# A change to a kernel

A Trainium2 kernel in raw Bass. Each change is traced through the code before it is run; then its result is given, and at the end why.

## The inputs

From the reference program:

~~~python
kernel_name = 'mk_sandwich_d1_jaxref_r8_62fee7'
~~~

The reference program's inputs, by name, type and shape:

~~~text
L0_attn_x: float32 [32, 256, 128]
L0_attn_Wq: float32 [128, 1024]
L0_attn_Wk: float32 [128, 1024]
L0_attn_Wv: float32 [128, 1024]
L0_attn_Wo: float32 [1024, 128]
L0_attn_Wf: float32 [128, 16]
L0_attn_bf: float32 [16]
L0_attn_Wg: float32 [128, 1024]
L0_attn_qnw: float32 [1024]
L0_attn_knw: float32 [1024]
L0_attn_onw: float32 [64]
L0_attn_kconv_w: float32 [1024, 4]
L0_attn_vconv_w: float32 [1024, 4]
L0_ffn_n1_w: float32 [128]
L0_ffn_n2_w: float32 [128]
L0_ffn_wq: float32 [128, 128]
L0_ffn_wk: float32 [128, 128]
L0_ffn_wv: float32 [128, 128]
L0_ffn_wo: float32 [128, 128]
L0_ffn_qn_w: float32 [8]
L0_ffn_kn_w: float32 [8]
L0_ffn_gate_w: float32 [4, 128]
L0_ffn_e0_up: float32 [256, 128]
L0_ffn_e0_down: float32 [128, 256]
L0_ffn_e1_w1: float32 [256, 128]
L0_ffn_e1_w2: float32 [256, 128]
L0_ffn_e1_down: float32 [128, 256]
L0_ffn_e2_l1: float32 [256, 128]
L0_ffn_e2_l2: float32 [256, 256]
L0_ffn_e2_l3: float32 [256, 256]
L0_ffn_e2_l4: float32 [128, 256]
L0_ffn_e3_down: float32 [128, 128]
L0_ffn_e3_up: float32 [256, 128]
L0_ffn_e3_out: float32 [128, 256]
~~~

## The kernel

This version passes the check below. Parts that the changes do not touch are left out, as marked.

~~~python
from contextlib import ExitStack
import numpy as np
import concourse.bass as bass
from concourse import mybir
F32 = mybir.dt.float32
F16 = mybir.dt.float16
I32 = mybir.dt.int32
BF16 = mybir.dt.bfloat16
ALU = mybir.AluOpType
ACT = mybir.ActivationFunctionType
X = mybir.AxisListType.X
P = 128
D = 128
T = 256
TT = T // P
H, DH = 16, 64
C = H * DH
CT = C // P
TAPS = 4
HB, DB = 16, 8
SLOT = 32
NE = 4
HID = 256
MUTE = 32
PAIRS = H // 2
HALF = 512
# ... lines 27 to 35 left out
SERIES = [1.0 / (2 * k + 1) for k in range(8, 0, -1)]
WORK = ([("A", "k00"), ("A", "k01"), ("A", "k10"), ("A", "k11"), ("B", "kpT"), ("B", "qpT")]
        + [("A", n) for n in ("kT0", "qT0", "kT1", "qT1", "kT2", "qT2", "kT3", "qT3")]
        + [("B", "oB0"), ("B", "oB1"), ("B", "aT"), ("E", "down0"), ("E", "down1"), ("B", "wo0"), ("B", "wo1"),
# ... lines 40 to 46 stand in the diff
BLOCKS_AHEAD = {"X": 2, "A": 1, "B": 0, "E": -1}
class Segment:
    def __init__(self, n, offset):
        self.n, self.offset = n, offset
    def of(self, signal, n):
        return self.offset[signal.block] * signal.per + n
    def at(self, block, signal, n):
        return self.offset[block] * signal.per + n
class Signal:
    def __init__(self, sem, block, per):
        self.sem, self.block, self.per = sem, block, per
class Ring:
    def __init__(self, size, uses, segments):
        self.size, self.at, n = size, {}, 0
        self.names = [name for _, name in uses]
        for seg in segments:
# ... lines 63 to 66 left out
    def place(self, seg, name):
        n = self.at[seg.n, name]
        return n % self.size, n // self.size
def build(nc, x_in, w, out):
    NB = x_in.shape[0]
    periods = range(-BLOCKS_AHEAD["X"], NB - BLOCKS_AHEAD["E"])
    segments = [Segment(n, {block: i + ahead for block, ahead in BLOCKS_AHEAD.items() if 0 <= i + ahead < NB})
                for n, i in enumerate(periods)]
    with ExitStack() as ctx:
# ... lines 76 to 81 left out
        def signal(name, block, per):
            return Signal(sem(name), block, per)
        work_banks = [psum(f"work{i}", [P, HALF]) for i in range(2)]
        score_banks = [psum(f"scores{i}", [P, 2, HALF]) for i in range(2)]
# ... lines 86 to 88 left out
        identb = sb("identb", [P, P], BF16)
        mask = sb("mask", [P, P], BF16)
        tri = sb("tri", [P, T])
        before = sb("before", [P, TT, NE, NE])
# ... lines 93 to 106 left out
        up0, up1, up2, l1 = (sb(n, [P, 2, HID], F16) for n in ("e0_upT", "e1_w1T", "e1_w2T", "e2_l1T"))
        l2, l3 = (sb(n, [P, 2, 2, HID], F16) for n in ("e2_l2T", "e2_l3T"))
        e3d = sb("e3_downT", [P, 2, D], F16)
        e3u = sb("e3_upT", [P, 2, HID], F16)
# ... lines 111 to 126 left out
        k_turned = pair(region(3))
        q_turned = [channels(o_sb[:].rearrange("p t h d -> p t (h d)")[:, a, 0:C].bitcast(F16)) for a in range(2)]
# ... lines 129 to 137 left out
        probs = [sb(f"probs{i}", [P, 2, 3 * P]) for i in range(2)]
# ... lines 139 to 141 left out
        k2 = sb("k2", [P, 2, CT, T], F16)
        q2 = sb("q2", [P, 2, CT, T], F16)
# ... lines 144 to 173 left out
        qTb = sb("qTb", [P, 4, 4, T], F16)
# ... lines 175 to 189 left out
        h0, h1 = (hid01[:, 2 * i * T:2 * (i + 1) * T].bitcast(F16).rearrange("p (a c t) -> p a c t", a=2, c=2)
                  for i in range(2))
        outT_b = region(2)[:, 0:1024].rearrange("p (g t) -> p g t", g=4)
        h2a, h2b, h3b = (sb(f"hid{i}", [P, 2, 2, T], F16) for i in range(3))
        h2c = h2a
        h3a = sb("h3a", [P, 2, 1, T], F16)
# ... lines 196 to 223 left out
        q_summed = signal("q_summed", "A", 4)
        k_summed = signal("k_summed", "A", 4)
        qk_scale = signal("qk_scale", "A", 2 + ROOT_STEPS)
# ... lines 227 to 232 stand in the diff
        o_normed = signal("o_normed", "A", TT)
        y_ready = signal("y_ready", "A", TT)
        o_stats = signal("o_stats", "B", 4)
# ... lines 236 to 247 left out
        h1_hi, h1_lo = signal("h1_hi", "B", 1), signal("h1_lo", "B", 1)
# ... lines 249 to 251 left out
        qk_summed = signal("qk_summed", "B", 1)
        b_scale = signal("b_scale", "B", 1 + ROOT_STEPS)
        qk_normed = signal("qk_normed", "B", 1)
# ... lines 255 to 261 stand in the diff
        x2_head = signal("x2_head", "B", 1)
        x2_squared = signal("x2_squared", "B", 1)
        x2_summed = signal("x2_summed", "B", 1)
# ... lines 265 to 283 left out
        score_ring = Ring(2, SCORES, segments)
        probs_ring = Ring(2, ATTENTION, segments)
        scores_ready = [sem(f"scores_ready{i}") for i in range(2)]
        scores_read = [sem(f"scores_read{i}") for i in range(2)]
        probs_used = [sem(f"probs_used{i}") for i in range(2)]
        work_filled = [sem(f"work_filled{i}") for i in range(4)] + scores_ready
        work_freed = [sem(f"work_freed{i}") for i in range(4)] + scores_read
# ... lines 291 to 293 left out
        def place(seg, name):
            ring = ring_of(name)
            slot, before_it = ring.place(seg, name)
            return slot + {id(work): 0, id(spare): 2, id(score_ring): 4}[id(ring)], before_it
# ... lines 298 to 300 left out
        def used(seg, name):
            slot, before_it = place(seg, name)
            return work_freed[slot], before_it + 1
        def wait_used(eng, seg, names):
            latest = {}
            for name in names:
                latest[place(seg, name)[0]] = name
            for name in latest.values():
                eng.wait_ge(*used(seg, name))
# ... lines 310 to 312 left out
        def run(engine, *stages):
            for seg in segments:
                for block, stage in stages:
                    if block in seg.offset:
                        stage(seg)
# ... lines 318 to 327 left out
        at = [0]
# ... lines 329 to 343 left out
        at[0] = max(at[0], 2048)
# ... lines 345 to 368 left out
        def _(sp):
# ... lines 370 to 383 left out
                sp.wait_ge(x1_ready.sem, seg.at("A", x1_ready, 0))
                sp.dma_start(x_keep[:], tokens_of(x_in, b)).then_inc(x_copied.sem, 16)
            def move_cum(seg):
# ... lines 387 to 395 left out
                for i, at_row in enumerate(decay_rows):
                    sp.dma_start(q2[at_row:at_row + 3, i], src[i]).then_inc(decay_loaded.sem, 16)
                    sp.dma_start(k2[at_row + 3:at_row + 6, i], src[i]).then_inc(decay_loaded.sem, 16)
            def stack_unit(seg, name, turned, u, done, nat_of_hi, cross_of_hi, nat_of_lo, cross_of_lo):
# ... lines 400 to 402 left out
                for dst in nat_of_hi:
                    sp.dma_start(dst[lower, 0, cs], turned_hi[lower, cs]).then_inc(done[u].sem, 16)
                    sp.dma_start(dst[upper, 1, cs], turned_hi[upper, cs]).then_inc(done[u].sem, 16)
                for dst in cross_of_hi:
                    sp.dma_start(dst[upper, 0, cs], turned_hi[lower, cs]).then_inc(done[u].sem, 16)
                    sp.dma_start(dst[lower, 1, cs], turned_hi[upper, cs]).then_inc(done[u].sem, 16)
                sp.wait_ge(*used(seg, name))
                for dst in nat_of_lo:
                    sp.dma_start(dst[lower, 0, cs], turned_lo[lower, cs]).then_inc(done[u].sem, 16)
                    sp.dma_start(dst[upper, 1, cs], turned_lo[upper, cs]).then_inc(done[u].sem, 16)
                for dst in cross_of_lo:
                    sp.dma_start(dst[upper, 0, cs], turned_lo[lower, cs]).then_inc(done[u].sem, 16)
                    sp.dma_start(dst[lower, 1, cs], turned_lo[upper, cs]).then_inc(done[u].sem, 16)
            def stack_k(seg, u):
                stack_unit(seg, f"kT{u}", k_turned, u, k_stacked, (k1, k2), (), (), (k1,))
# ... lines 418 to 423 left out
                sp.dma_start(tokens_of(out, b), x1_keep[:]).then_inc(out_stored.sem, 16)
            run(sp, ("X", load_x), ("A", load_residual), ("A", stack), ("E", store), ("X", move_cum))
            sp.wait_ge(out_stored.sem, 16 * NB)
# ... lines 427 to 433 stand in the diff
            def step(ins):
                steps[0] += 1
                ins.then_inc(pool_init, 1)
                pool.wait_ge(pool_init, steps[0])
            step(pool.memset(ident[:], 1.0))
            step(pool.affine_select(out=ident[:], in_=ident[:], compare_op=ALU.is_equal, fill=0.0, base=0,
                                    pattern=[[-1, P]], channel_multiplier=1))
            step(pool.tensor_copy(ident16[:], ident[:]))
            step(pool.tensor_copy(identb[:], ident[:]))
            step(pool.memset(tri[:], 1.0))
            step(pool.affine_select(out=tri[:], in_=tri[:], compare_op=ALU.is_ge, fill=0.0, base=0,
                                    pattern=[[1, T]], channel_multiplier=-1))
            step(pool.memset(mask[:], 0.0))
            step(pool.affine_select(out=mask[:], in_=mask[:], compare_op=ALU.is_ge, fill=MASKED, base=0,
                                    pattern=[[1, P]], channel_multiplier=-1))
            step(pool.memset(before[:], 1.0))
            step(pool.affine_select(out=before[:], in_=before[:], compare_op=ALU.is_gt, fill=0.0, base=0,
                                    pattern=[[0, TT], [1, NE], [-1, NE]], channel_multiplier=0))
# ... lines 452 to 472 left out
            def rsqrt(seg, done, n, dst, src, name, tmp):
                cols = src.shape[-1]
                pool.tensor_tensor(tmp, src, eps[name][:, 0:cols], ALU.add).then_inc(done.sem, 1)
                pool.wait_ge(done.sem, seg.of(done, n))
                pool.tensor_tensor(dst, tmp, mhalf[:, 0:cols], ALU.pow).then_inc(done.sem, 1)
# ... lines 478 to 480 left out
            def square_k(t, half):
                def stage(seg):
                    lo = half * HALF
                    pool.wait_ge(*used(seg, f"k{t}{half}"))
                    pool.tensor_tensor(ksq[:, t, lo:lo + HALF], ks[:, t, lo:lo + HALF], ks[:, t, lo:lo + HALF],
                                       ALU.mult).then_inc(k_squared.sem, 1)
# ... lines 487 to 492 stand in the diff
                if part == 0:
                    pool.wait_ge(q_normed.sem, seg.of(q_normed, 2))
                    pool.wait_ge(*used(seg, "qT3"))
                pool.wait_ge(o_copied.sem, seg.of(o_copied, end))
                num = o_sb[:, :, hh, 0:DH]
                pool.tensor_tensor(osq.rearrange("p t (h d) -> p t h d", d=DH)[:, :, hh, :], num, num, ALU.mult)\
                    .then_inc(o_squared.sem, 1)
            def norm_o(seg):
# ... lines 501 to 527 left out
            def stack_unit(seg, name, turned, u, done, nat_of_hi, cross_of_hi, nat_of_lo, cross_of_lo):
# ... lines 529 to 531 left out
                for dst in nat_of_hi:
                    pool.dma_start(dst[lower, 0, cs], turned_hi[lower, cs]).then_inc(done[u].sem, 16)
                    pool.dma_start(dst[upper, 1, cs], turned_hi[upper, cs]).then_inc(done[u].sem, 16)
                for dst in cross_of_hi:
                    pool.dma_start(dst[upper, 0, cs], turned_hi[lower, cs]).then_inc(done[u].sem, 16)
                    pool.dma_start(dst[lower, 1, cs], turned_hi[upper, cs]).then_inc(done[u].sem, 16)
                pool.wait_ge(*used(seg, name))
                for dst in nat_of_lo:
                    pool.dma_start(dst[lower, 0, cs], turned_lo[lower, cs]).then_inc(done[u].sem, 16)
                    pool.dma_start(dst[upper, 1, cs], turned_lo[upper, cs]).then_inc(done[u].sem, 16)
                for dst in cross_of_lo:
                    pool.dma_start(dst[upper, 0, cs], turned_lo[lower, cs]).then_inc(done[u].sem, 16)
                    pool.dma_start(dst[lower, 1, cs], turned_lo[upper, cs]).then_inc(done[u].sem, 16)
            def stack_q(seg, u):
                stack_unit(seg, f"qT{u}", q_turned, u, q_stacked, (q2,), (q1,), (q1,), ())
            def square_x2(seg):
# ... lines 548 to 552 left out
            def route(seg):
# ... lines 554 to 556 left out
            def rstd_f(seg):
                pool.wait_ge(f_stats.sem, seg.of(f_stats, 4))
                rsqrt(seg, f_rstd, 1, rs_x[:], mv_f[:, :, 1], "ln", t_x[:])
            run(pool, square_k(0, 0), ("B", rstd_o), ("B", rstd_b), square_k(0, 1), square_k(1, 0), ("B", square_b),
# ... lines 561 to 568 stand in the diff
            def filled(seg, name):
                bank, slot, n = work_of(seg, name)
                act.wait_ge(work_filled[slot], n + 1)
                return bank, slot
            def project_q(name):
                def stage(seg):
                    t, lo = int(name[1]), int(name[2]) * HALF
                    bank, slot = filled(seg, name)
                    if name == "q00":
                        act.wait_ge(o_summed.sem, seg.of(o_summed, 0))
                    act.activation(qsq[:, t, lo:lo + HALF], bank[:], ACT.Square).then_inc(q_squared.sem, 1)
                    act.activation(qs[:, t, lo:lo + HALF], bank[:], ACT.Copy).then_inc(work_freed[slot], 1)
                return "A", stage
            def tanh_kg_of(name):
                def stage(seg):
                    n = KG_UNITS.index(name)
                    bank, slot = filled(seg, name)
                    if n >= 2:
                        act.wait_ge(*used(seg, KG_UNITS[n - 2]))
                    else:
                        act.wait_ge(*used(segments[seg.n - 1], V_UNITS[n + 2]))
                    act.activation(tanh_a[:, n % 2, :], bank[:], ACT.Tanh, scale=0.5).then_inc(tanh_kg.sem, 1)
                return "A", stage
            def tanh_of_v(seg, n):
                bank, _ = filled(seg, V_UNITS[n])
                if n >= 2:
                    act.wait_ge(*used(seg, V_UNITS[n - 2]))
# ... lines 596 to 629 left out
                exps(seg, "A", steps)
            def copy_outT_b(seg, half):
                act.wait_ge(*multiplied(seg, f"B{4 * half + 3}"))
                act.activation(outT_b[:, 2 * half:2 * half + 2, :].rearrange("p g t -> p (g t)"), out_banks[half][:],
                               ACT.Copy).then_inc(outT_b_ready.sem, 1)
            def keep(seg):
                act.wait_ge(out_stored.sem, seg.at("B", out_stored, 0))
                act.wait_ge(x1_ready.sem, seg.at("B", x1_ready, 1))
# ... lines 638 to 640 left out
                act.wait_ge(f_norm.sem, seg.at("B", f_norm, 0))
# ... lines 642 to 645 left out
            def copy_qkv(t):
                def stage(seg):
                    bank, slot = filled(seg, f"qkv{t}")
                    if t == 0:
                        act.wait_ge(k_lo.sem, seg.of(k_lo, 0))
                        act.wait_ge(q_lo.sem, seg.of(q_lo, 0))
                    act.activation(qk[:, t].rearrange("p a h d -> p (a h d)"), bank[:, 0:2 * D], ACT.Copy)\
                       .then_inc(qk_copied.sem, 1)
                    act.activation(vb[:, t, :, 0:DB], bank[:, 2 * D:3 * D].rearrange("p (h d) -> p h d", d=DB),
                                   ACT.Copy).then_inc(work_freed[slot], 1)
                return "B", stage
            def fetch_exp(seg):
# ... lines 658 to 660 left out
            def turned_pads(seg, name):
                bank, slot = filled(seg, name)
                return bank[:].bitcast(F16).rearrange("p (j t) -> p j t", j=4), slot
            def copy_first_k(seg):
                kturned, _ = turned_pads(seg, "kpT")
                act.activation(kTb[:, 0], kturned[:, 0], ACT.Copy).then_inc(k_spread.sem, 1)
            def copy_first_q(seg):
                qturned, _ = turned_pads(seg, "qpT")
                for r in range(4):
                    rows = slice(r * SLOT, (r + 1) * SLOT)
                    act.activation(qTb[rows, 0, r, :], qturned[rows, 0], ACT.Copy).then_inc(q_spread.sem, 1)
            def copy_other_pads(seg):
                kturned, kslot = turned_pads(seg, "kpT")
# ... lines 674 to 685 stand in the diff
            def copy_xfT(seg):
                bank, _ = filled(seg, "xfT")
                act.activation(xfT[:, 0], bank[:, 0:T], ACT.Copy).then_inc(xfT_hi.sem, 1)
# ... lines 689 to 695 stand in the diff
                if n >= 2:
                    act.wait_ge(hid_lo.sem, seg.of(hid_lo, LO_PARTS.index(gelus[n - 2]) + 1))
                act.activation(gelu32[n % 2][:, 0:cols], bank[:, 0:cols], ACT.Gelu).then_inc(hid_hi.sem, 1)
                act.activation(dst[:, 0].rearrange("p c t -> p (c t)"), bank[:, 0:cols], ACT.Gelu)\
                   .then_inc(work_freed[slot], 1)
            def tanh_e1(seg):
                bank, slot = filled(seg, "e1a")
                act.wait_ge(qk_summed.sem, seg.of(qk_summed, 1))
                act.activation(tanh_b[:], bank[:], ACT.Tanh, scale=0.5).then_inc(tanh_b_ready.sem, 1)
            def hi_e1(seg):
                act.wait_ge(*used(seg, "e1b"))
                act.activation(h1[:, 0].rearrange("p c t -> p (c t)"), tanh_b[:], ACT.Copy).then_inc(h1_hi.sem, 1)
            def turned_y(seg):
                for n, name in enumerate(("yTa", "yTb")):
                    slot = score_ring.place(seg, name)[0]
                    filled(seg, name)
                    act.activation(yT[0][:, 4 * n:4 * n + 4, :].rearrange("p c t -> p (c t)"),
                                   score_banks[slot][:].rearrange("p i t -> p (i t)"), ACT.Copy).then_inc(hi_a.sem, 1)
            def v_unit(n):
                return "X", lambda s: tanh_of_v(s, n)
            def gelu_of(name, dst):
                return "E", lambda s: gelu(s, name, dst)
            def turn(name, dst, *units):
                return "A", lambda s: turned(s, name, dst, units)
            def attend_b(*pairs):
                return "B", lambda s: exps(s, "B", pairs)
# ... lines 722 to 732 stand in the diff
                attend_a(4), tanh_kg_of("g10"), tanh_kg_of("g11"), attend_a(5), ("X", copy_xT), attend_a(6),
                ("X", gate), ("B", copy_xfT), attend_a(7), ("B", tanh_e1), ("B", route), ("B", hi_e1), ("B", keep),
                v_unit(0), v_unit(1), v_unit(2), v_unit(3), ("A", turned_y), ("B", fetch_gelu))
        @block.vector
        def _(dve):
            dve.wait_ge(s_load, loads_total)
            steps = [0]
            def step(ins):
                steps[0] += 1
                ins.then_inc(dve_init, 1)
# ... lines 743 to 763 left out
            for n, (srcs, scale, dst) in enumerate(groups):
                cols = sum(-(-r // P) * c if r >= P else r for _, r, c, _ in srcs)
# ... lines 766 to 777 left out
            def filled(seg, name):
                bank, slot, n = work_of(seg, name)
                dve.wait_ge(work_filled[slot], n + 1)
                return bank, slot
# ... lines 782 to 802 left out
            def stats_x(seg):
# ... lines 804 to 826 left out
            def gates_log(seg):
# ... lines 828 to 845 left out
            def take_cum(seg):
# ... lines 847 to 864 left out
            def silu(seg, name, th, th_ready, dst):
# ... lines 866 to 870 left out
                dve.scalar_tensor_tensor(out=dst, in0=th, scalar=1.0, in1=src, op0=ALU.add, op1=ALU.mult)\
                   .then_inc(work_freed[slot], 1)
            def silu_kg(name):
                m, t, lo, n = name[0], int(name[1]), int(name[2]) * HALF, KG_UNITS.index(name)
                return "A", lambda s: silu(s, name, tanh_a[:, n % 2, :], (tanh_kg.sem, s.of(tanh_kg, n + 1)),
                                           {"k": ks, "g": gs}[m][:, t, lo:lo + HALF])
            def silu_v(n):
                def stage(seg):
                    t, half = divmod(n, 2)
                    if "A" in seg.offset:
                        dve.wait_ge(*multiplied(seg, f"A{PAIRS - 1}"))
                    silu(seg, V_UNITS[n], tanh_a[:, n % 2, :], (tanh_v.sem, seg.of(tanh_v, n + 1)),
                         vs[:, t, half * 8:half * 8 + 8, 0:DH])
                return "X", stage
            def sum_qk(seg, t, m):
                for half in range(2):
                    lo, hh = half * HALF, slice(half * 8, half * 8 + 8)
                    squared, src, at_row = {"k": (k_squared, ksq, 0), "q": (q_squared, qsq, 1)}[m]
                    dve.wait_ge(squared.sem, seg.of(squared, 2 * t + half + 1))
                    dve.tensor_reduce(ss_qk[:, at_row, t, hh], by_head(src[:, t, lo:lo + HALF]), X, ALU.add)\
                       .then_inc((k_summed, q_summed)[at_row].sem, 1)
            def root_qk(seg):
                for n, (summed, eps_of) in enumerate(((k_summed, 4 * DH * EPS_A), (q_summed, DH * EPS_A))):
                    dve.wait_ge(summed.sem, seg.of(summed, 4))
# ... lines 895 to 900 stand in the diff
                    dve.wait_ge(qk_scale.sem, seg.of(qk_scale, qk_scale.per))
                hh = slice(half * 8, half * 8 + 8)
                for n, (x_t, done) in enumerate(((ks, k_normed), (qs, q_normed))):
                    cols = x_t.rearrange("p t (h d) -> p t h d", d=DH)[:, :, hh, :]
                    r = r_qk[:, n, :, hh].unsqueeze(3).broadcast_to([P, TT, H // 2, DH])
                    dve.tensor_tensor(cols, cols, r, ALU.mult).then_inc(done.sem, 1)
            def split_turned(seg, name, dst, units):
                for u in units:
                    bank, slot = filled(seg, f"{name}{u}")
                    dve.wait_ge(hi_a.sem, seg.of(hi_a, TURNED.index(f"{name}{u}") + 1))
                    if name != "qT":
                        hi, lo = (part[:, 2 * u:2 * u + 2, :].rearrange("p c t -> p (c t)") for part in dst)
                        dve.tensor_tensor(lo, bank[:], hi, ALU.subtract).then_inc(work_freed[slot], 1)
# ... lines 914 to 919 left out
                    last.then_inc(work_freed[slot], 1)
# ... lines 921 to 940 left out
            def gate_o(seg):
# ... lines 942 to 945 left out
            def stats_of_o(seg):
                bank, slot = filled(seg, "attn_out")
                stats(seg, o_stats, lambda t: bank[:, t * D:(t + 1) * D], stats_o, mv_o)
            def layernorm_o(seg):
# ... lines 950 to 958 left out
                dve.wait_ge(x_copied.sem, seg.at("B", x_copied, 16))
                dve.tensor_tensor(x1[:], x_keep[:], x1[:], ALU.add).then_inc(x1_ready.sem, 1)
            def stats_of_b(seg):
# ... lines 962 to 967 left out
            def layernorm_b(seg):
                dve.wait_ge(b_rstd.sem, seg.at("B", b_rstd, 1))
# ... lines 970 to 972 left out
            def first_norm(seg):
# ... lines 974 to 977 left out
            def split_hT(seg):
# ... lines 979 to 981 left out
            def root_b(seg):
# ... lines 983 to 989 left out
            def pads(seg):
# ... lines 991 to 1014 left out
                    dve.wait_ge(f_norm.sem, seg.at("B", f_norm, 0))
# ... lines 1016 to 1029 left out
            def route(seg):
# ... lines 1031 to 1036 left out
            def route_weights(seg):
                dve.wait_ge(route_exp.sem, seg.at("E", route_exp, 1))
                dve.tensor_reduce(es[:], ex[:], X, ALU.add).then_inc(route_dve.sem, 1)
                dve.wait_ge(route_dve.sem, seg.at("E", route_dve, 1))
                dve.reciprocal(er[:], es[:]).then_inc(route_dve.sem, 1)
                dve.wait_ge(route_dve.sem, seg.at("E", route_dve, 2))
                dve.tensor_tensor(pr[:], ex[:], er[:].unsqueeze(2).broadcast_to([P, TT, NE]), ALU.mult)\
                   .then_inc(route_dve.sem, 1)
                dve.wait_ge(route_dve.sem, seg.at("E", route_dve, 3))
# ... lines 1046 to 1049 left out
                dve.wait_ge(route_cmp.sem, seg.at("E", route_cmp, 2))
                dve.tensor_tensor(ge[:], ge[:], before[:], ALU.mult).then_inc(route_cmp.sem, 1)
                dve.wait_ge(route_cmp.sem, seg.at("E", route_cmp, 3))
                dve.tensor_tensor(cnt[:], gt[:], ge[:], ALU.add).then_inc(route_cmp.sem, 1)
                dve.wait_ge(route_cmp.sem, seg.at("E", route_cmp, 4))
                dve.tensor_reduce(rank[:], cnt[:], X, ALU.add).then_inc(route_dve.sem, 1)
                dve.wait_ge(route_dve.sem, seg.at("E", route_dve, 4))
                dve.scalar_tensor_tensor(out=top[:], in0=rank[:], scalar=1.5, in1=pr[:], op0=ALU.is_lt,
                                         op1=ALU.mult).then_inc(route_sel.sem, 1)
                dve.wait_ge(route_sel.sem, seg.at("E", route_sel, 1))
                dve.tensor_reduce(tsum[:], top[:], X, ALU.add).then_inc(route_dve.sem, 1)
                dve.wait_ge(route_dve.sem, seg.at("E", route_dve, 5))
                dve.tensor_scalar(trec[:], tsum[:], 1e-8, None, ALU.add).then_inc(route_recip.sem, 1)
                dve.wait_ge(route_recip.sem, seg.at("E", route_recip, 1))
                dve.reciprocal(tsum[:], trec[:]).then_inc(route_recip.sem, 1)
                dve.wait_ge(route_recip.sem, seg.at("E", route_recip, 2))
                dve.tensor_tensor(wts[:], top[:], tsum[:].unsqueeze(2).broadcast_to([P, TT, NE]), ALU.mult)\
                   .then_inc(wts_ready.sem, 1)
            def lo_part(seg, dst, src, hi_ready):
                cols = dst.shape[2] * T
# ... lines 1070 to 1076 stand in the diff
                bank, slot = filled(seg, "e1a")
                dve.wait_ge(tanh_b_ready.sem, seg.of(tanh_b_ready, 1))
                dve.scalar_tensor_tensor(out=tanh_b[:], in0=tanh_b[:], scalar=1.0, in1=bank[:], op0=ALU.add,
                                         op1=ALU.mult).then_inc(work_freed[slot], 1)
                bank, slot = filled(seg, "e1b")
# ... lines 1082 to 1089 stand in the diff
                for n, name in enumerate(("yTa", "yTb")):
                    slot = score_ring.place(seg, name)[0]
                    dve.wait_ge(hi_a.sem, seg.of(hi_a, TURNED.index(name) + 1))
                    hi, lo = (part[:, 4 * n:4 * n + 4, :].rearrange("p c t -> p (c t)") for part in yT)
                    dve.tensor_tensor(lo, score_banks[slot][:].rearrange("p i t -> p (i t)"), hi, ALU.subtract)\
                       .then_inc(scores_read[slot], 1)
            def mix(seg, experts):
                if experts[0] == 0:
                    dve.wait_ge(wts_ready.sem, seg.at("E", wts_ready, 1))
                banks = [(filled(seg, f"down{t}") if experts[0] == 0 else work_of(seg, f"down{t}"))
                         for t in range(TT)]
                for e in experts:
                    for t in range(TT):
# ... lines 1103 to 1106 left out
                        dve.scalar_tensor_tensor(out=acc, in0=bank[:, e * P:e * P + D - MUTE],
                                                 scalar=wts[:, t, e:e + 1], in1=acc, op0=ALU.mult,
                                                 op1=ALU.add)\
                           .then_inc(mixed.sem if e < NE - 1 else work_freed[slot], 1)
# ... lines 1111 to 1113 left out
            def finish(seg):
# ... lines 1115 to 1120 left out
                dve.wait_ge(x1_copied.sem, seg.at("E", x1_copied, 1))
                dve.tensor_tensor(x1_keep[:], ex_out[:], x1_keep[:], ALU.add).then_inc(out_ready.sem, 1)
            def turn(name, dst, *units):
# ... lines 1124 to 1145 stand in the diff
            pe.wait_ge(s_load, loads_total)
            pe.wait_ge(s_const, 1)
            for n, (srcs, _, _) in enumerate(groups):
# ... lines 1149 to 1151 left out
                for _, rows, cols, src in srcs:
                    for c in range(cols // P):
                        for r in range(-(-rows // P)):
                            m = min(P, rows)
# ... lines 1156 to 1161 left out
            def take(seg, name):
# ... lines 1163 to 1167 left out
                pe.wait_ge(work_freed[slot], n)
                return bank, work_filled[slot]
            def turn(seg, name, src):
                bank, full = take(seg, name)
                for t in range(TT):
                    last = pe.transpose(bank[:, t * P:(t + 1) * P], src[:, t], ident[:])
                last.then_inc(full, 1)
# ... lines 1175 to 1213 left out
            def cumulate(seg):
# ... lines 1215 to 1227 left out
            def turn_k(seg, units):
                pe.wait_ge(k_normed.sem, seg.of(k_normed, units[-1] // 2 + 1))
                turn_heads(seg, "kT", ks, units)
            def turn_q(seg, units):
                pe.wait_ge(q_normed.sem, seg.of(q_normed, units[-1] // 2 + 1))
                turn_heads(seg, "qT", qs, units)
            BLOCKS = ((slice(0, T), 0, slice(0, T)), (slice(T, T + P), 1, slice(P, T)))
            def scores_a(seg, p):
                slot, n = score_ring.place(seg, f"A{p}")
                pe.wait_ge(scores_read[slot], n)
                rows = (slice(0, DH + 6), slice(0, P))
                for i in range(2):
                    for cols, s, toks in BLOCKS:
# ... lines 1241 to 1253 stand in the diff
                for i in range(2):
                    keys, pr = [vs[:, s, 2 * p + i, :] for s in range(TT)], probs[slot][:, i]
                    pe.matmul(bank[:, 0, i, :], pr[:, 0:P], keys[0], start=True, stop=True)
                    pe.matmul(bank[:, 1, i, :], pr[:, P:T], keys[0], start=True, stop=False)
                    last = pe.matmul(bank[:, 1, i, :], pr[:, T:T + P], keys[1], start=False, stop=True)
                last.then_inc(probs_used[slot], 1)
            def attention_a(seg, steps):
                if steps[0] == 0:
                    pe.wait_ge(decay_loaded.sem, seg.at("A", decay_loaded, 64))
                for p in steps:
                    if p < PAIRS:
# ... lines 1265 to 1273 left out
            def turn_y(seg):
# ... lines 1275 to 1297 left out
            def qkv_b(t):
                def stage(seg):
                    bank, full = take(seg, f"qkv{t}")
                    pe.wait_ge(*used(seg, "hT"))
                    for a, b in PARTS:
                        last = pe.matmul(bank[:, 0:3 * D], hT[:, a, t * P:(t + 1) * P], wqkv[:, b],
                                         start=(a, b) == PARTS[0], stop=(a, b) == PARTS[-1])
                    last.then_inc(full, 1)
                return "B", stage
            def turn_pads(seg):
# ... lines 1308 to 1317 left out
            def scores_b(seg, p):
                slot, n = score_ring.place(seg, f"B{p}")
                pe.wait_ge(scores_read[slot], n)
                j, r = divmod(2 * p, 4)
                first, second = (score_banks[slot][:, s] for s in range(2))
                two = qTb[:, j, r:r + 2, :]
                pe.matmul(first.rearrange("p (i t) -> p i t", i=2), kTb[:, j, 0:P], two, start=True, stop=False)
                pe.matmul(first.rearrange("p (i t) -> p i t", i=2)[:, :, 0:P], identb[:],
                          mask[:].unsqueeze(1).broadcast_to([P, 2, P]), start=False, stop=True)
                pe.matmul(second[:, 0:T].rearrange("p (i t) -> p i t", i=2), kTb[:, j, P:T], two[:, :, P:T],
                          start=True, stop=False)
                pe.matmul(second[:, 0:T].rearrange("p (i t) -> p i t", i=2), identb[:],
                          mask[:].unsqueeze(1).broadcast_to([P, 2, P]), start=False, stop=True)\
                  .then_inc(scores_ready[slot], 1)
# ... lines 1332 to 1339 stand in the diff
                for s in range(TT):
                    for i in range(2):
                        head = 2 * p + i
                        g, j = divmod(head, 4)
                        dst = out_banks[g // 2][j * SLOT:(j + 1) * SLOT, (g % 2) * T + s * P:(g % 2 + 1) * T]
# ... lines 1345 to 1355 left out
            def attention_b(seg, steps):
                for p in steps:
                    if p == 0:
                        pe.wait_ge(k_spread.sem, seg.of(k_spread, 1))
                        pe.wait_ge(q_spread.sem, seg.of(q_spread, 2))
                    if p == 1:
                        pe.wait_ge(q_spread.sem, seg.of(q_spread, 4))
                    if p == 2:
# ... lines 1364 to 1369 stand in the diff
                    if p >= 1:
                        values_b(seg, p - 1)
            def turn_out(seg):
                wait_used(pe, seg, ["oB0", "oB1"])
                turn(seg, "aT", ao[:].rearrange("p t h d -> p t (h d)"))
            def output_b(seg):
                for t in range(TT):
                    bank, full = take(seg, f"wo{t}")
                    pe.wait_ge(*used(seg, "aT"))
                    pe.matmul(bank[:, 0:D - MUTE], aT[:, t * P:(t + 1) * P], wo_b[:, MUTE:], start=True, stop=True)\
                      .then_inc(full, 1)
            def layer(seg, name, weights, inputs, cols=HID):
# ... lines 1382 to 1392 left out
            def wait_lo(seg, name):
                pe.wait_ge(hid_lo.sem, seg.of(hid_lo, LO_PARTS.index(name) + 1))
# ... lines 1395 to 1397 left out
            def route(seg):
# ... lines 1399 to 1405 left out
            def on_x(name, weights, cols=HID):
                return "E", lambda s: layer(s, name, flat_pair(weights), flat_pair(xfT), cols)
            def gate_of_x(name, weights):
                return "B", lambda s: layer(s, name, flat_pair(weights), flat_pair(xfT))
            def deeper(name, weights, before_it, inputs):
                def stage(seg):
                    wait_lo(seg, before_it)
                    layer(seg, name, tiled_pair(weights) if len(weights.shape) == 4 else flat_pair(weights),
                          tiled_pair(inputs))
                return "E", stage
            def experts_down(seg):
                steps = [(k, a, b) for k in range(2) for a, b in PARTS]
                for t in range(TT):
                    bank, full = take(seg, f"down{t}")
                    for e, name, hid in ((0, "e0", h0), (3, "e3b", h3b), (2, "e2c", h2c), (1, "e1", h1)):
                        if name == "e1":
                            pe.wait_ge(h1_lo.sem, seg.at("E", h1_lo, 1))
# ... lines 1423 to 1429 left out
            def k_unit(*units):
                return "A", lambda s: turn_k(s, units)
            def q_unit(*units):
                return "A", lambda s: turn_q(s, units)
            def attend_a(*steps):
                return "A", lambda s: attention_a(s, steps)
            def attend_b(*steps):
                return "B", lambda s: attention_b(s, steps)
            def project_a(*names):
                return "A", lambda s: project(s, names)
            def project_v(n):
                def stage(seg):
                    if "A" in seg.offset and V_UNITS[n] in spare.names:
                        pe.wait_ge(o_copied.sem, seg.of(o_copied, PAIRS))
                    project(seg, [V_UNITS[n]])
                return "X", stage
            def taps_of(name, first, end):
# ... lines 1447 to 1462 stand in the diff
def kernel(**inputs):
    import numpy as _np
    import concourse.bacc as _bacc
# ... lines 1466 to 1480 left out
~~~

## The check

Each version is built for the chip and then run in the instruction-level simulator with its race detector on. The run must end, and the outputs must be finite and agree with the reference within bounds. A version can fail by a data race, a semaphore race, a deadlock, NaN or inf, wrong values, a read of memory that it has not written, or a refusal by the build. The simulator fills memory that was never written with NaN and refuses most reads of bytes that still belong to an earlier tile. The race detector takes semaphore waits and drains, with what follows from them, as order. Queue order serves between TensorE's matmuls and transposes, except in the row-tile case below; on another engine it does not order a compute instruction's write after an earlier compute instruction's read, whatever the distance. It also counts as data races, when nothing orders them, two engines on one PSUM bank and 32-partition quadrant, reads included; two matmuls from different row tiles of one tiling mode into one bank and quadrant; and two Pool instructions in which different Q7 cores both read or both write the same 16 partitions, the cores being counted from each operand's start partition. A wait on an engine's compute instruction covers its earlier compute instructions. Most reads of SBUF or PSUM bytes last written under another tensor's name are refused, padding included.

## Change 1, to the kernel above

~~~diff
--- before.py
+++ after.py
@@ -40,7 +40,7 @@
            ("A", "g00"), ("A", "g01"), ("A", "g10"), ("A", "g11"), ("X", "xT"), ("X", "gate_logits"), ("B", "xfT"),
            ("B", "route"), ("B", "e1a"), ("B", "e1b"), ("X", "v00"), ("X", "v01"), ("X", "cum")])
 SPARE = [("A", "q00"), ("B", "attn_out"), ("E", "e2a"), ("B", "hT"), ("A", "q01"), ("B", "qkv0"), ("B", "qkv1"),
-         ("E", "e3a"), ("A", "q10"), ("E", "e0"), ("A", "q11"), ("E", "e2b"), ("X", "v10"), ("X", "v11")]
+         ("E", "e3a"), ("E", "e2b"), ("A", "q10"), ("E", "e0"), ("A", "q11"), ("X", "v10"), ("X", "v11")]
 ATTENTION = [("B", f"B{p}") for p in range(PAIRS)] + [("A", f"A{p}") for p in range(PAIRS)]
 SCORES = [("E", "e3b"), ("E", "e2c")] + ATTENTION + [("A", "yTa"), ("A", "yTb")]
 TURNED = ["kT0", "qT0", "kT1", "qT1", "kT2", "qT2", "kT3", "qT3", "yTa", "yTb"]
@@ -227,6 +227,7 @@
         k_normed = signal("k_normed", "A", 2)
         q_normed = signal("q_normed", "A", 2)
         o_copied = signal("o_copied", "A", PAIRS)
+        causal = signal("causal", "A", PAIRS)
         o_squared = signal("o_squared", "A", 3)
         o_summed = signal("o_summed", "A", 3)
         o_scale = signal("o_scale", "A", 2 + ROOT_STEPS)
@@ -255,7 +256,8 @@
         q_weighted = signal("q_weighted", "B", 1)
         k_hi, k_lo = signal("k_hi", "B", 2), signal("k_lo", "B", 1)
         q_hi, q_lo = signal("q_hi", "B", 2), signal("q_lo", "B", 1)
-        q_spread = signal("q_spread", "B", 7)
+        q_spread = signal("q_spread", "B", 6)
+        q_spread_dve = signal("q_spread_dve", "B", 1)
         k_spread = signal("k_spread", "B", 1)
         outT_b_ready = signal("outT_b_ready", "B", 2)
         den_ready = signal("den_ready", "B", TT)
@@ -427,7 +429,7 @@
         O_PARTS = [(0, 4), (4, 6), (6, 8)]
         KG_UNITS = ["k00", "k01", "k10", "k11", "g00", "g01", "g10", "g11"]
         V_UNITS = ["v00", "v01", "v10", "v11"]
-        LO_PARTS = ("e2a", "e3a", "e0", "e2b", "e3b", "e2c")
+        LO_PARTS = ("e2a", "e3a", "e2b", "e0", "e3b", "e2c")
         @block.gpsimd
         def _(pool):
             steps = [0]
@@ -487,6 +489,17 @@
                 return "A", stage
             def heads(ap):
                 return ap.rearrange("p t (h d) -> p (t h) d", d=DH)
+            def cut(*pairs):
+                def stage(seg):
+                    for p in pairs:
+                        slot, n = score_ring.place(seg, f"A{p}")
+                        pool.wait_ge(scores_read[slot], n + 1)
+                        ahead = probs[slot][:].rearrange("p i (b t) -> p i b t", b=3)
+                        for b in (0, 2):
+                            ins = pool.affine_select(out=ahead[:, :, b, :], in_=ahead[:, :, b, :], compare_op=ALU.is_ge,
+                                                     fill=0.0, base=0, pattern=[[0, 2], [1, P]], channel_multiplier=-1)
+                        ins.then_inc(causal.sem, 1)
+                return "A", stage
             def square_o(seg, part):
                 first, end = O_PARTS[part]
                 hh = slice(2 * first, 2 * end)
@@ -561,8 +574,8 @@
                 ("B", weight_q), ("B", norm_b), square_k(1, 1),
                 ("X", rstd_a), ("A", lambda s: stack_q(s, 0)),
                 ("A", lambda s: stack_q(s, 1)), ("A", lambda s: stack_q(s, 2)), ("A", lambda s: stack_q(s, 3)),
-                ("E", rstd_f), ("B", square_x2), ("A", lambda s: square_o(s, 0)),
-                ("A", lambda s: square_o(s, 1)), ("B", route), ("A", lambda s: square_o(s, 2)), ("A", norm_o))
+                cut(0, 1), ("E", rstd_f), cut(2), ("B", square_x2), cut(3, 4), ("A", lambda s: square_o(s, 0)), cut(5, 6),
+                ("A", lambda s: square_o(s, 1)), ("B", route), cut(7), ("A", lambda s: square_o(s, 2)), ("A", norm_o))
         @block.scalar
         def _(act):
             act.wait_ge(s_init, 1)
@@ -674,12 +687,9 @@
                 act.activation(kTb[:, 1:4].rearrange("p j t -> p (j t)"), kturned[:, 1:4].rearrange("p j t -> p (j t)"),
                                ACT.Copy).then_inc(work_freed[kslot], 1)
                 qturned, qslot = turned_pads(seg, "qpT")
-                for r in range(4):
+                for r in range(2):
                     rows = slice(r * SLOT, (r + 1) * SLOT)
-                    last = act.activation(qTb[rows, 1:4, r, :], qturned[rows, 1:4], ACT.Copy)
-                    if r < 3:
-                        last.then_inc(q_spread.sem, 1)
-                last.then_inc(work_freed[qslot], 1)
+                    act.activation(qTb[rows, 1:4, r, :], qturned[rows, 1:4], ACT.Copy).then_inc(q_spread.sem, 1)
             def copy_aT(seg):
                 bank, slot = filled(seg, "aT")
                 act.activation(aT[:], bank[:, 0:T], ACT.Copy).then_inc(work_freed[slot], 1)
@@ -689,7 +699,7 @@
             def route(seg):
                 act.wait_ge(route_shift.sem, seg.of(route_shift, 1))
                 act.activation(ex[:], ls[:], ACT.Exp).then_inc(route_exp.sem, 1)
-            gelus = ("e2a", "e3a", "e0", "e2b", "e3b", "e2c")
+            gelus = ("e2a", "e3a", "e2b", "e0", "e3b", "e2c")
             def gelu(seg, name, dst):
                 n, cols = gelus.index(name), dst.shape[2] * T
                 bank, slot = filled(seg, name)
@@ -722,11 +732,12 @@
             def attend_a(*steps):
                 return "A", lambda s: attention_a(s, steps)
             run(act, project_q("q00"), tanh_kg_of("k00"), tanh_kg_of("k01"), gelu_of("e2a", h2a), ("B", copy_hT),
-                tanh_kg_of("k10"), project_q("q01"), copy_qkv(0), copy_qkv(1), gelu_of("e3a", h3a), tanh_kg_of("k11"),
-                project_q("q10"), gelu_of("e0", h0), project_q("q11"), gelu_of("e2b", h2b), gelu_of("e3b", h3b),
-                ("B", copy_first_k), ("B", copy_first_q), gelu_of("e2c", h2c), ("B", fetch_exp),
-                attend_b(0, 1), ("B", copy_other_pads), attend_b(2), turn("kT", k_turned, 0), attend_b(3), turn("qT", q_turned, 0), attend_b(4),
-                turn("kT", k_turned, 1), attend_b(5), ("B", lambda s: copy_outT_b(s, 0)), turn("qT", q_turned, 1),
+                tanh_kg_of("k10"), project_q("q01"), copy_qkv(0), copy_qkv(1), gelu_of("e3a", h3a), gelu_of("e2b", h2b),
+                tanh_kg_of("k11"), project_q("q10"), gelu_of("e0", h0), project_q("q11"), gelu_of("e3b", h3b),
+                gelu_of("e2c", h2c), ("B", copy_first_k), ("B", copy_first_q), ("B", fetch_exp),
+                attend_b(0, 1), ("B", copy_other_pads), turn("kT", k_turned, 0), attend_b(2), turn("qT", q_turned, 0),
+                attend_b(3), turn("kT", k_turned, 1), attend_b(4), turn("qT", q_turned, 1), attend_b(5),
+                ("B", lambda s: copy_outT_b(s, 0)),
                 turn("kT", k_turned, 2), attend_b(6), turn("qT", q_turned, 2), turn("kT", k_turned, 3), attend_b(7),
                 turn("qT", q_turned, 3), ("B", lambda s: copy_outT_b(s, 1)),
                 attend_a(0, 1), ("B", copy_aT), attend_a(2, 3), ("B", keep_head), tanh_kg_of("g00"), tanh_kg_of("g01"),
@@ -895,6 +906,13 @@
                     dve.tensor_scalar(v_qk[:, n], ss_qk[:, n], eps_of, None, ALU.add).then_inc(qk_scale.sem, 1)
                 flat = [ap[:].rearrange("p a t h -> p (a t h)") for ap in (r_qk, v_qk, a_qk, y_qk)]
                 root(seg, qk_scale, 2, *flat)
+            def copy_other_q(seg):
+                bank, slot = filled(seg, "qpT")
+                qturned = bank[:].bitcast(F16).rearrange("p (j t) -> p j t", j=4)
+                for r, done in ((2, q_spread_dve.sem), (3, work_freed[slot])):
+                    rows = slice(r * SLOT, (r + 1) * SLOT)
+                    dve.wait_ge(q_spread.sem, seg.of(q_spread, 4 if r == 2 else 6))
+                    dve.tensor_copy(qTb[rows, 1:4, r, :], qturned[rows, 1:4]).then_inc(done, 1)
             def scale_qk(seg, half):
                 if half == 0:
                     wait_used(dve, seg, ["q10", "q11"])
@@ -1070,7 +1088,7 @@
                 dve.wait_ge(*hi_ready)
                 dve.tensor_tensor(dst[:, 1].rearrange("p c t -> p (c t)"), src[:, 0:cols],
                                   dst[:, 0].rearrange("p c t -> p (c t)"), ALU.subtract).then_inc(hid_lo.sem, 1)
-            gelus = ("e2a", "e3a", "e0", "e2b", "e3b", "e2c")
+            gelus = ("e2a", "e3a", "e2b", "e0", "e3b", "e2c")
             def gelu_lo(name, dst):
                 return "E", lambda s: lo_part(s, dst, gelu32[gelus.index(name) % 2], used(s, name))
             def swiglu(seg):
@@ -1082,8 +1100,8 @@
                 dve.wait_ge(*used(seg, "e1a"))
                 dve.tensor_tensor(tanh_b[:], tanh_b[:], bank[:], ALU.mult).then_inc(work_freed[slot], 1)
             def swiglu_lo(seg):
-                dve.wait_ge(*used(seg, "e1b"))
-                dve.wait_ge(h1_hi.sem, seg.of(h1_hi, 1))
+                dve.wait_ge(*used(segments[seg.n - 1], "e1b"))
+                dve.wait_ge(h1_hi.sem, seg.at("E", h1_hi, 1))
                 dve.tensor_tensor(h1[:, 1].rearrange("p c t -> p (c t)"), tanh_b[:],
                                   h1[:, 0].rearrange("p c t -> p (c t)"), ALU.subtract).then_inc(h1_lo.sem, 1)
             def split_y(seg):
@@ -1124,22 +1142,22 @@
                 return "A", lambda s: split_turned(s, name, dst, units)
             def copy(*pairs):
                 return "A", lambda s: copy_o(s, pairs)
-            run(dve, silu_kg("k00"), ("B", stats_of_o), ("B", layernorm_o), ("B", stats_of_b), silu_kg("k01"),
-                ("B", layernorm_b), gelu_lo("e2a", h2a), ("B", split_hT), silu_kg("k10"),
-                ("A", lambda s: sum_qk(s, 0, "k")), ("B", root_b), gelu_lo("e3a", h3a), silu_kg("k11"), ("B", pads),
-                gelu_lo("e0", h0), gelu_lo("e2b", h2b), ("A", lambda s: sum_qk(s, 0, "q")),
+            run(dve, silu_kg("k00"), ("E", swiglu_lo), ("B", stats_of_o), ("B", layernorm_o), ("B", stats_of_b),
+                ("B", layernorm_b), silu_kg("k01"), ("B", split_hT), silu_kg("k10"), gelu_lo("e2a", h2a),
+                ("A", lambda s: sum_qk(s, 0, "k")), ("B", root_b), gelu_lo("e3a", h3a), gelu_lo("e2b", h2b),
+                silu_kg("k11"), ("B", pads), gelu_lo("e0", h0), ("A", lambda s: sum_qk(s, 0, "q")),
                 ("A", lambda s: sum_qk(s, 1, "k")), ("A", lambda s: sum_qk(s, 1, "q")), ("A", root_qk),
-                ("A", lambda s: scale_qk(s, 0)), turn("kT", k_turned, 0), ("A", lambda s: scale_qk(s, 1)),
-                turn("qT", q_turned, 0), ("B", first_norm),
-                gelu_lo("e3b", h3b), turn("kT", k_turned, 1), turn("qT", q_turned, 1), ("X", stats_x),
-                gelu_lo("e2c", h2c), turn("kT", k_turned, 2), turn("qT", q_turned, 2),
+                ("A", lambda s: scale_qk(s, 0)), ("B", copy_other_q), ("X", stats_x), turn("kT", k_turned, 0),
+                ("A", lambda s: scale_qk(s, 1)), turn("qT", q_turned, 0), ("B", first_norm), gelu_lo("e3b", h3b),
+                turn("kT", k_turned, 1), gelu_lo("e2c", h2c), turn("qT", q_turned, 1),
+                turn("kT", k_turned, 2), turn("qT", q_turned, 2),
                 ("X", layernorm_x), turn("kT", k_turned, 3), turn("qT", q_turned, 3), ("E", route_weights),
                 ("B", outputs_b), ("E", lambda s: mix(s, (0, 1, 2, 3))), copy(0),
                 ("E", stats_of_out), copy(1), ("E", finish), ("B", residual_b), silu_kg("g00"), silu_kg("g01"), copy(2),
                 ("B", normalize_b), silu_kg("g10"), silu_kg("g11"), copy(3), copy(4), ("X", split_xT), copy(5),
                 ("X", gates), ("B", split_xfT), ("A", lambda s: sum_o(s, 0)), copy(6), ("B", route), ("B", swiglu),
                 ("A", lambda s: sum_o(s, 1)), copy(7), ("A", lambda s: sum_o(s, 2)), ("A", root_o), silu_v(0),
-                silu_v(1), ("X", gates_log), ("A", gate_o), silu_v(2), silu_v(3), ("B", swiglu_lo), ("X", take_cum),
+                silu_v(1), ("A", gate_o), silu_v(2), ("X", gates_log), silu_v(3), ("X", take_cum),
                 ("A", split_y), ("X", split_cum))
         @block.tensor
         def _(pe):
@@ -1241,13 +1259,11 @@
                         dst = score_banks[slot][:, i, cols]
                         keys = slice(s * P, (s + 1) * P)
                         pe.matmul(dst, k1[:, i, p, keys], q1[:, i, p, toks], start=True, stop=False)
-                        pe.matmul(dst, k2[rows[i], i, p, keys], q2[rows[i], i, p, toks], start=False, stop=False)
-                        last = pe.matmul(score_banks[slot][:, i, cols.start:cols.start + P], identb[:], mask[:],
-                                         start=False, stop=True)
+                        last = pe.matmul(dst, k2[rows[i], i, p, keys], q2[rows[i], i, p, toks], start=False, stop=True)
                 return last.then_inc(scores_ready[slot], 1)
             def values_a(seg, p):
                 slot, n = score_ring.place(seg, f"A{p}")
-                pe.wait_ge(scores_read[slot], n + 1)
+                pe.wait_ge(causal.sem, seg.of(causal, p + 1))
                 if p > 1:
                     pe.wait_ge(o_copied.sem, seg.of(o_copied, p - 1))
                 bank = out_banks[p % 2][:, 0:4 * (DH + 1)].rearrange("p (t h d) -> p t h d", t=TT, h=2)
@@ -1332,8 +1348,8 @@
             def values_b(seg, p):
                 slot, n = score_ring.place(seg, f"B{p}")
                 if p == 0:
-                    wait_used(pe, seg, ["e0", "q11", "e2b"] if "E" in seg.offset and "A" in seg.offset
-                              else ["e0", "e2b"] if "E" in seg.offset else ["q10", "q11"])
+                    wait_used(pe, seg, ["e0", "q11"] if "E" in seg.offset and "A" in seg.offset
+                              else ["e2b", "e0"] if "E" in seg.offset else ["q10", "q11"])
                     pe.wait_ge(o_copied.sem, seg.at("B", o_copied, PAIRS))
                 pe.wait_ge(scores_read[slot], n + 1)
                 flat = probs[slot][:].rearrange("p i t -> p (i t)")
@@ -1364,6 +1380,7 @@
                         pe.wait_ge(*used(seg, "kpT"))
                         pe.wait_ge(q_spread.sem, seg.of(q_spread, 6))
                     if p == 3:
+                        pe.wait_ge(q_spread_dve.sem, seg.of(q_spread_dve, 1))
                         pe.wait_ge(*used(seg, "qpT"))
                     if p < PAIRS:
                         scores_b(seg, p)
@@ -1447,16 +1464,15 @@
                 return "A", lambda s: project_taps(s, name, first, end)
             run(pe, project_a("q00", "k00"), ("B", output_a), project_a("k01"), on_x("e2a", l1), project_a("k10"),
                 ("B", turn_h), project_a("q01"), taps_of("k11", 0, 1), qkv_b(0), qkv_b(1), on_x("e3a", e3d, P),
-                taps_of("k11", 1, 4), project_a("q10"), on_x("e0", up0), project_a("q11"),
-                deeper("e2b", l2, "e2a", h2a), deeper("e3b", e3u, "e3a", h3a), ("B", turn_pads),
-                deeper("e2c", l3, "e2b", h2b),
-                attend_b(0, 1, 2), k_unit(0), attend_b(3), q_unit(0), attend_b(4), k_unit(1), attend_b(5), q_unit(1),
+                deeper("e2b", l2, "e2a", h2a), taps_of("k11", 1, 4), project_a("q10"), on_x("e0", up0),
+                project_a("q11"), deeper("e3b", e3u, "e3a", h3a), deeper("e2c", l3, "e2b", h2b), ("B", turn_pads),
+                attend_b(0, 1), k_unit(0), attend_b(2), q_unit(0), attend_b(3), k_unit(1), attend_b(4), q_unit(1), attend_b(5),
                 k_unit(2), attend_b(6), q_unit(2), k_unit(3), attend_b(7), q_unit(3), attend_b(8),
                 attend_a(0), ("B", turn_values_b), attend_a(1), ("B", turn_out), ("E", experts_down), attend_a(2),
                 ("B", output_b), attend_a(3), project_a("g00", "g01"), attend_a(4), project_a("g10", "g11"),
                 attend_a(5), ("X", turn_x), attend_a(6), ("X", gate_logits), ("B", turn_xf), attend_a(7), ("B", route),
                 gate_of_x("e1a", up1), gate_of_x("e1b", up2), attend_a(8), project_v(0), project_v(1), project_v(2),
-                project_v(3), ("X", cumulate), ("A", turn_y))
+                project_v(3), ("A", turn_y), ("X", cumulate))
 _NAMES = ["x", "Wq", "Wk", "Wv", "Wo", "Wf", "bf", "Wg", "qnw", "knw", "onw", "kconv_w", "vconv_w"]
 _FFN = ["n1_w", "n2_w", "wq", "wk", "wv", "wo", "qn_w", "kn_w", "gate_w", "e0_up", "e0_down", "e1_w1", "e1_w2",
         "e1_down", "e2_l1", "e2_l2", "e2_l3", "e2_l4", "e3_down", "e3_up", "e3_out"]
~~~

### Trace

1. Hunks in order.
- `SPARE`: "e2b" moves to before "q10" (spare PSUM ring).
- New signal `causal`, 8 per A block.
- `q_spread` goes from 7 to 6 per block; `q_spread_dve` is new, 1 per block.
- `LO_PARTS` and both `gelus` tuples put e2b before e0.
- Pool gains `cut`, which edits `probs` in place, and its run list interleaves the cuts.
- ACT `copy_other_pads` drops r=2,3 and the qpT release.
- ACT order: e2b and e2c earlier, kT/qT turns interleaved differently.
- DVE gains `copy_other_q`; `swiglu_lo` becomes an E stage; stats_x, gate_o, gates_log and others move.
- PE `scores_a` loses its mask matmul; `values_a` waits on `causal`; the `values_b` names change; p==3 gains a wait; PE order changes, with turn_y before cumulate.

2. Spare ring. A full segment gives q00 0, attn_out 1, e2a 0, hT 1, q01 0, qkv0 1, qkv1 0, e3a 1, e2b 0, q10 1, e0 0, q11 1, v10 0, v11 1. PE takes them in this order: e3a, `deeper("e2b"...)`, q10, e0, q11. Uses match places. `values_b` at p=0 must have both spare banks free. With E and A the last two are e0, q11; with E only, `["e2b", "e0"]`; with A only, q10, q11. Each pair is adjacent in the ring, so both slots are covered whatever the starting parity.

3. Hid buffers. The `hid_lo` order on DVE is e2a, e3a, e2b, e0, e3b, e2c, equal to `LO_PARTS`. The `gelu32` index is 0,1,0,1,0,1. ACT waits are e2b on 1, e0 on 2, e3b on 3, e2c on 4, all the previous user of the half. h2c is h2a: ACT e2c waits for the filled e2c bank, which PE fills after e2b read h2a, so that overwrite is ordered.
Can the early e2b lock up? PE e2b needs lo e2a, and DVE reaches that after silu k10. That needs tanh k10, which ACT issues after gelu e2a and copy_hT, and copy_hT needs `turn_h`, ahead of e2b on PE. Then ACT k11 needs PE taps issued after e2b, and DVE silu k11 comes after gelu_lo e2b. Every arrow points backwards in the lists.

4. qpT split. ACT makes 4 increments in `copy_first_q` and 2 in `copy_other_pads`, total 6, matching per=6. DVE r=2 waits for 4, r=3 waits for 6.
Do two engines meet in one bank and quadrant? ACT's all-quadrant reads end at count 4. After that ACT reads rows 0-31 and 32-63 while DVE reads 64-95; r=3 reads 96-127. Quadrants differ, and the PSUM page confines collisions to bank × quadrant. The release of qpT comes from r=3, after `q_spread` 6, so ACT's reads are covered when PE retakes the bank.
PE p=2 reads qTb[:,1,0:2], ACT's parts, under `q_spread` 6. PE p=3 reads r=2,3 under `q_spread_dve` 1 and used qpT. Overwriting qTb from the previous block is held by `filled(seg, "qpT")`, after earlier PE reads.

5. The turn order. kT0 shares slot 0 with kpT, freed in copy_other_pads after attend_b(0,1); PE issues k_unit(0) after attend_b(0,1), so ACT gets its scores first. qT0 needs qpT, freed by DVE `copy_other_q`; DVE gets there after `scale_qk(0)`, and ACT reaches count 6 without needing qT0. ACT turn kT0 precedes attend_b(2), as PE does. qT1 needs qT0 freed by DVE after `scale_qk(1)`, which needs no later PE work in the printed lines.

6. `cut`. slot comes from `score_ring`; `probs` are indexed the same in `values_a`. All ring groups are of even length, so the score and probs rings agree. [P,2,3P] as (b t) with b=3 gives b=0 for s=0,t<P and b=2 for s=1, the two blocks formerly masked at columns 0 and 256. The select pattern `[[0, 2], [1, P]]`, multiplier -1, is_ge keeps t>=s, the same as `mask`. Its shape is [P,2,P], matching the operand; SBUF only, so legal for Pool.
Only the b=2 select increments, and a wait on it covers b=0. The two writes are disjoint, with the same start partition. PE gets ACT's b=1 data through Pool's `scores_read` wait. ACT's refill waits on `probs_used`, incremented by PE after the causal wait.

7. Pool order against PE. values 0 and 1 need causal 1, 2 from `cut(0, 1)`, after stack_q(3). rstd_f needs DVE stats_of_out, after mix and copy(0): experts_down precedes attend_a(2) and values 0 is in attend_a(1). cut(2) is needed in attend_a(3), later. square_x2 sits behind DVE residual_b or normalize_b; the latter needs copy(2), values 2 and cut(2), already earlier. cut(3) is needed in attend_a(4); square_o(0) needs copy(3), needing cut(3), before it. square_o(1) needs copy(5), after cut(5,6). cut(6) needs PE scores 6, issued before values 5, which waits on cut(5). cut(7) follows Pool route; PE values 7 comes after PE route and e1b, whose slot DVE frees after copy(6), which needs only cut(6). No cycle.

8. Unmasked exponentials. The entries with t<s in those two blocks are now exp(score + decay of the wrong sign). For s=127, t=0 this is minus the sum of 127 log gates. Would it exceed about 88 and give inf in fp32? A gate near one half would come close; a biased gate would not. The gate bias and Exp lines are left out. Any inf would be replaced by `fill=0.0` before PE reads it, since a select does not multiply. Output values stay right either way; an inspection of intermediates could object. This remains the open point.

9. `swiglu_lo` as E. Segment n handles the block that was B in n-1: `used(segments[seg.n - 1], "e1b")` and `seg.at("E", h1_hi, 1)` name that block; PE waits `seg.at("E", h1_lo, 1)` later in the same segment. One increment per block remains.
tanh_b now lives into the next segment. ACT's rewrite waits on `qk_summed`, a later DVE instruction. That wait suggests a shared buffer with the squares; Pool square_b comes after rstd_b, fed by DVE stats_of_b, issued after swiglu_lo, so it is covered as well. The allocation of tanh_b is left out. h1[:,1] was last read by experts_down, whose banks DVE already waited for in mix.

10. Tail. turn_y before cumulate: it needs gate_o, now earlier on DVE, and score slots freed by A6, A7. cumulate needs gates_log, which follows silu_v(2), whose bank PE projected already. The early stats_x depends on `load_x`, whose waits are left out; SP issues it first in the segment. Semaphore growth is two.

11. Weighing. No printed line shows a fault. The riskiest new access is Pool's in-place write of `probs` before PE reads it, closed by `pe.wait_ge(causal.sem, seg.of(causal, p + 1))`. Residual risks are overflow in the unmasked exp, and aliases in unseen allocations for tanh_b and for the earlier stats_x. The forecast is a pass.

Verdict before the run: it passes the check (chance of passing: 73 in 100).

### Result

The version passed the check. It also gave the right result on a Trainium2 chip.

## Why change 1 passed

A near version failed with a data race:

~~~text
PsumBankConflict: PSUM bank conflict (core 0): DVE READ(work1) and the earlier Activation READ(work1) both use PSUM bank 1, partitions 64-95, and nothing orders them: the earlier instruction is Activation instruction #71 and engine DVE is only synchronized with Activation instructions through #67.
Prior Instruction I-5265 : ACT Activation out=[dt.float16@qTb_set+262656:[[4096, 32], [1, 256]]] in=[dt.float16@work1_set+65536:[[1024, 32], [1, 256]], 0, 1, 0] func=ActivationFunctionType.Copy  update:S[q_spread]++1
[cut]
~~~

From that version to this one:

~~~diff
--- before.py
+++ after.py
@@ -912,6 +912,5 @@
                 for r, done in ((2, q_spread_dve.sem), (3, work_freed[slot])):
                     rows = slice(r * SLOT, (r + 1) * SLOT)
-                    if r == 3:
-                        dve.wait_ge(q_spread.sem, seg.of(q_spread, 6))
+                    dve.wait_ge(q_spread.sem, seg.of(q_spread, 4 if r == 2 else 6))
                     dve.tensor_copy(qTb[rows, 1:4, r, :], qturned[rows, 1:4]).then_inc(done, 1)
             def scale_qk(seg, half):
~~~

The easiest place to break is the qpT bank, which two engines now read. ACT's `copy_first_q` reads all four row groups, `qturned[rows, 0]`, with one `q_spread` increment each; `copy_other_pads` then reads rows 0-63 for two more. DVE's `copy_other_q` reads partitions 64-95, then 96-127, of the same bank. The PSUM page counts two engines on one bank and 32-partition quadrant as a collision, reads included.

The line that keeps it right is `dve.wait_ge(q_spread.sem, seg.of(q_spread, 4 if r == 2 else 6))`. Count 4 puts ACT's r=2 and r=3 first copies before either DVE read. Count 6 puts all of ACT's reads before r=3's copy increments `work_freed[slot]`, so PE cannot refill the bank early.

The near version waited only under `if r == 3:`. Its r=2 copy had just the `filled(seg, "qpT")` wait on PE. The message names that pair: DVE READ(work1) against an ACT read of work1, bank 1, partitions 64-95, whose output is a 32-row, 256-column piece of `qTb` with `update:S[q_spread]++1`. That is ACT's first copy for r=2. The rule comes from the message and the PSUM page, which measured read against read as colliding on trn2. The near version on a chip: not run.

The trace in hindsight. The forecast was right. Step 4 decided it: it asked whether two engines meet in one bank and quadrant and closed it with counts 4 and 6, exactly the wait the near version lacked for r=2.

Steps 8, 9 and 10 rested in part on left-out lines: the gate and Exp lines, the allocation of tanh_b, and the waits of `load_x`. The simulator pass settles for the checked inputs that the unmasked exponentials cause no failure, and that neither the tanh_b lifetime nor the earlier stats_x races. The chip run shows a right result only.

To carry over. When part of a PSUM bank's evacuation moves to a second engine, check for each 32-partition quadrant that the new reader waits for the old engine's last read there, since two reads collide too, and that the releasing instruction follows all reads of both.
